# A change to a kernel

A Trainium2 kernel in raw Bass. Each change is traced through the code before it is run; then its result is given, and at the end why.

## The inputs

The reference program's inputs, by name, type and shape:

~~~text
x: float32 [1250, 768]
src: int32 [41250]
dst: int32 [41250]
L0_gnn_W_fc: float32 [64, 64]
L0_gnn_attn_l: float32 [12, 64]
L0_gnn_attn_r: float32 [12, 64]
L0_gnn_W_res: float32 [64, 64]
L0_mix_w_qkv: float32 [768, 2304]
L0_mix_w_proj: float32 [768, 768]
L0_mix_b_proj: float32 [768]
L0_ffn_Wg: float32 [3, 768]
L0_ffn_W1: float32 [3, 768, 384]
L0_ffn_b1: float32 [3, 384]
L0_ffn_W2: float32 [3, 384, 768]
L0_ffn_b2: float32 [3, 768]
L1_gnn_W: float32 [768, 768]
L1_gnn_b: float32 [768]
L1_mix_W_qkv: float32 [768, 2304]
L1_mix_b_qkv: float32 [2304]
L1_mix_W_proj: float32 [768, 768]
L1_mix_b_proj: float32 [768]
L1_ffn_ln1_g: float32 [768]
L1_ffn_ln1_b: float32 [768]
L1_ffn_qkv_w: float32 [768, 2304]
L1_ffn_qkv_b: float32 [2304]
L1_ffn_proj_w: float32 [768, 768]
L1_ffn_proj_b: float32 [768]
L1_ffn_ln2_g: float32 [768]
L1_ffn_ln2_b: float32 [768]
L1_ffn_gate_w: float32 [768, 8]
L1_ffn_w1: float32 [8, 768, 384]
L1_ffn_b1: float32 [8, 384]
L1_ffn_w2: float32 [8, 384, 768]
L1_ffn_b2: float32 [8, 768]
~~~

## The kernel

This version passes the check below. Parts that the changes do not touch are left out, as marked.

~~~python
from contextlib import ExitStack
import concourse.bass as bass
from concourse import mybir
F32 = mybir.dt.float32
F16 = mybir.dt.float16
F32R = mybir.dt.float32r
BF16 = mybir.dt.bfloat16
I32 = mybir.dt.int32
ALU = mybir.AluOpType
ACT = mybir.ActivationFunctionType
AX_X = mybir.AxisListType.X
P = 128
N = 1250
D = 768
KT = D // P
TT = 125
NT = N // TT
H = 12
E = 41250
# ... lines 20 to 23 left out
BIG = 3.0e38
# ... lines 25 to 48 left out
def stage_adjacency(nc, g, src, dst):
    g.new_stage()
    with ExitStack() as c:
# ... lines 52 to 64 left out
        before = g.sb(c, "before", [NT, NT], F32)
# ... lines 66 to 69 left out
        SLOTS = 2
# ... lines 71 to 82 left out
        used = g.sem("adj_onehots_used")
# ... lines 84 to 91 left out
        with nc.Block() as block:
# ... lines 93 to 99 left out
            def _(pool):
# ... lines 101 to 111 left out
                with pool.Fori(0, NT) as b:
                    pool.wait_ge(staged_s, b + 1)
                    pool.sem_inc(mask_turn, 1)
                    pool.tensor_scalar(no_edge_row, staged[:, :], 0.5, -BIG, ALU.is_lt, ALU.mult).then_inc(masked_s, 1)
                    pool.wait_ge(masked_s, b + 2)
                    pool.tensor_copy(g.no_edge[:, bass.ds(b, 1)].squeeze(1), no_edge_row).then_inc(mask_kept, 1)
                    pool.wait_ge(mask_kept, b + 1)
            @block.vector
            def _(dve):
# ... lines 121 to 138 left out
                dve.scalar_tensor_tensor(out=touches[:, :], in0=range_rows[:, 1], scalar=block_lo[:, 0:1],
                                         in1=touches[:, :], op0=ALU.is_ge, op1=ALU.mult).then_inc(vec, 1)
                dve.wait_ge(vec, 9)
                dve.tensor_tensor(range_rows[:, :, :], tile_idf[:, :, :], wide(touches[:, :], 2), ALU.mult).then_inc(vec, 1)
# ... lines 143 to 145 left out
                dve.tensor_scalar(first_last[:, 2:3], first_last[:, 1:2], -1.0, float(ES), ALU.mult, ALU.add).then_inc(cnt, 1)
# ... lines 147 to 160 left out
                dve.sem_inc(used, SLOTS)
                with dve.Fori(0, NT) as b:
# ... lines 163 to 165 left out
                    with dve.Fori(lo, hi) as i:
                        t = nc.s_assert_within(dve.snap(i + shift), 0, ES - 1)
                        slot = dve.snap(i % SLOTS)
                        dve.wait_ge(used, i + 1)
# ... lines 170 to 190 left out
            def _(pe):
# ... lines 192 to 205 left out
                with pe.Fori(0, NT) as b:
# ... lines 207 to 212 left out
                    with pe.Fori(lo, hi) as i:
# ... lines 214 to 220 left out
                        op.then_inc(used, 1)
# ... lines 222 to 262 left out
def stage_store(nc, g, out, add=None):
# ... lines 264 to 302 left out
def stage_norm(nc, g, name, src, dst, gamma=None, beta=None, acc=None):
    g.new_stage()
    with ExitStack() as c:
# ... lines 306 to 322 left out
        with nc.Block() as block:
            if gamma is not None:
# ... lines 325 to 329 left out
            def _(pe):
# ... lines 331 to 335 left out
                for n, (c0, w) in enumerate(CHUNKS):
                    total(n, lambda k: src[:, k, c0:c0 + w], n, summed)
# ... lines 338 to 341 left out
            def _(act):
                def to_mean(n):
# ... lines 344 to 347 left out
                    act.activation(mean[:, n % 2, 0:w], ps[n][:, 0:w], ACT.Copy, scale=1.0 / D).then_inc(meaned, 1)
                def to_square(n):
# ... lines 350 to 353 left out
                    act.activation(square[:, n % 2, :, 0:w], dst[:, :, c0:c0 + w], ACT.Square).then_inc(squared, 1)
                def to_std(n):
# ... lines 356 to 359 left out
                    act.activation(std[:, n % 2, 0:w], ps[3 + n][:, 0:w], ACT.Sqrt, bias=g.eps5[:, 0:1],
                                   scale=1.0 / D).then_inc(rooted, 1)
# ... lines 362 to 369 left out
                if gamma is not None:
                    act.wait_ge(gb_loaded, 32)
                    act.wait_ge(scaled, n_ch)
                    for k in range(KT):
                        act.activation(dst[:, k, :], dst[:, k, :], ACT.Identity, bias=gb[:, 1, k:k + 1], scale=gb[:, 0, k:k + 1])
            @block.vector
            def _(dve):
                if acc is not None:
                    dve.tensor_tensor(acc[:, :, :], acc[:, :, :], src[:, :, :], ALU.add).then_inc(acc_added, 1)
                    dve.wait_ge(acc_added, 1)
                for n, (c0, w) in enumerate(CHUNKS):
                    dve.wait_ge(meaned, n + 1)
                    dve.tensor_tensor(dst[:, :, c0:c0 + w], src[:, :, c0:c0 + w], wide(mean[:, n % 2, 0:w], KT),
                                      ALU.subtract).then_inc(centred, 1)
                for n, (c0, w) in enumerate(CHUNKS):
# ... lines 385 to 390 left out
                    dve.tensor_tensor(dst[:, :, c0:c0 + w], dst[:, :, c0:c0 + w], wide(rstd[:, n % 2, 0:w], KT),
                                      ALU.mult).then_inc(scaled, 1)
def stage_gat_project(nc, g, W):
    g.new_stage()
    with ExitStack() as c:
# ... lines 396 to 415 left out
        with nc.Block() as block:
# ... lines 417 to 421 left out
            def _(sp):
                sp.wait_ge(cleared, 2)
                for n, w in enumerate((W["L0_gnn_W_fc"], W["L0_gnn_W_res"])):
                    for h in range(2):
                        sp.dma_start(w_rows[64 * h:64 * h + 64, n, 64 * h:64 * h + 64], w).then_inc(loaded, 16)
                for n, a in enumerate((W["L0_gnn_attn_l"], W["L0_gnn_attn_r"])):
                    sp.dma_start(attn_rows[:, n], a.rearrange("(p h) e -> p (h e)", h=2)).then_inc(loaded, 16)
                sp.dma_start(g.counts_dram, g.counts_T[:, :, :]).then_inc(spilled, 16)
# ... lines 430 to 434 left out
            def _(pe):
# ... lines 436 to 445 left out
                for t in range(NT):
                    if t >= 3:
                        pe.wait_ge(ft_kept, t - 2)
                    for k in range(KT):
                        op = pe.matmul(ps[2 * (t % 3) + k // 3][0:TT, (k % 3) * (P + 4):(k % 3 + 1) * (P + 4)],
                                       g.y_T[:, k, t * TT:(t + 1) * TT], rhs[:, k], start=True, stop=True)
                    op.then_inc(projected, 1)
                for t in range(NT):
# ... lines 454 to 456 left out
                    pe.transpose(ps[6 + t % 2][0:H, 0:TT], g.a_cols[:, t, 0], g.ident[0:TT, 0:TT]).then_inc(a_turned, 1)
            @block.vector
            def _(dve):
# ... lines 460 to 470 left out
                for t in range(NT):
                    dve.wait_ge(projected, t + 1)
                    for h in range(2):
                        part = ps[2 * (t % 3) + h][0:TT, 0:3 * (P + 4)].rearrange("p (k j) -> p k j", k=3)
                        for n in range(2):
                            op = dve.tensor_copy(g.a_cols[:, t, n, 6 * h:6 * h + 6].rearrange("p (k j) -> p k j", k=3),
# ... lines 477 to 489 left out
def stage_gat_rows(nc, g):
    g.new_stage()
    with ExitStack() as c:
# ... lines 493 to 501 left out
        with nc.Block() as block:
# ... lines 503 to 508 left out
            def _(dve):
                a1, a2 = g.a_cols[:, :, 0], g.a_cols[:, :, 1]
                dve.tensor_tensor(e_sum[:, :, :], a2, g.a1_max[:, :, :], ALU.add).then_inc(chain, 1)
                dve.wait_ge(chain, 1)
                dve.scalar_tensor_tensor(out=e_max[:, :, :], in0=e_sum[:, :, :], scalar=0.2, in1=e_sum[:, :, :],
                                         op0=ALU.mult, op1=ALU.max).then_inc(chain, 1)
                dve.wait_ge(chain, 2)
                dve.tensor_tensor(uv[:, :, 0], a2, e_max[:, :, :], ALU.subtract).then_inc(chain, 1)
                dve.scalar_tensor_tensor(out=uv[:, :, 1], in0=a2, scalar=0.2, in1=e_max[:, :, :],
                                         op0=ALU.mult, op1=ALU.subtract).then_inc(chain, 1)
                dve.tensor_scalar(g.a1_fifth[:, :, :], a1, 0.2, None, ALU.mult).then_inc(chain, 1)
# ... lines 520 to 527 left out
                        pe.wait_ge(row_kept, t - 1)
                    pe.transpose(ps[t % 2][0:2 * H, 0:TT], uv[:, t].rearrange("p n h -> p (n h)"),
                                 g.ident[0:TT, 0:TT]).then_inc(turned, 1)
def stage_gat_attend(nc, g):
# ... lines 532 to 539 stand in the diff
        v_wide = g.sb(c, "v_wide", [TT, 2, N], F32)
        ft_one = g.sb(c, "ft_one", [TT, 2, NT, P], F32)
        ring = g.sb(c, "gat_ring", [TT, SLOTS, N], F32)
        den = g.sb(c, "gat_den", [P, N], F32)
        agg = g.sb(c, "gat_agg", [P, N], F32)
# ... lines 545 to 556 stand in the diff
        inv_s = g.sem("gata_inverted")
        mean_s = g.sem("gata_normed")
        res_s = g.sem("gata_residual")
        res_added = g.sem("gata_residual_added")
# ... lines 561 to 569 left out
        with nc.Block() as block:
            @block.sync
            def _(sp):
                for h in range(2):
                    for wide_t, o in ((u_wide, 0), (v_wide, H)):
                        sp.dma_start(wide_t[:, h], g.uv_dram[h + o:h + o + 1, :].partition_broadcast(TT)).then_inc(uv_loaded[h], 16)
                with sp.Fori(1, KT) as p:
                    for h in range(2):
                        sp.wait_ge(high_s, n2 * p - n2 + NT * (h + 1))
                        for wide_t, o in ((u_wide, 0), (v_wide, H)):
                            sp.dma_start(wide_t[:, h], g.uv_dram[bass.ds(p * 2 + h + o, 1), :].partition_broadcast(TT)).then_inc(uv_loaded[h], 16)
            @block.gpsimd
            def _(pool):
                def wait(sem, value):
                    pool.wait_ge(sem, value)
                    pool.sem_inc(pool_turn, 1)
                def load_ft(p, h):
                    ftp = g.ft[:, :, bass.ds(p, 1), :].squeeze(2)
                    pool.tensor_copy(ft_one[:, h, :, own[h]], ftp[:, :, own[h]]).then_inc(ft_s, 1)
                def body(p, q):
                    for i in range(n2):
                        if i == 0:
                            wait(used, n2 * p + SLOTS)
                            load_ft(p, 1)
# ... lines 594 to 602 stand in the diff
                load_ft(0, 0)
                pairs(pool, body)
            @block.scalar
            def _(act):
                act.sem_inc(taken, 2)
                def lower(p, i):
                    h, j = i // NT, i % NT
# ... lines 610 to 616 stand in the diff
                    for n, (c0, w) in enumerate(CHUNKS):
                        act.activation(den[own[h], c0:c0 + w], ps[3 * h + n][other[h], 0:w], ACT.Copy)
                        op = act.activation(agg[own[h], c0:c0 + w], ps[3 * h + n][own[h], 0:w], ACT.Copy)
                    op.then_inc(taken, 1)
# ... lines 621 to 631 stand in the diff
                    take(p, 0)
                pairs(act, body)
                take(KT - 1, 1)
            @block.vector
            def _(dve):
                dve.sem_inc(used, SLOTS)
# ... lines 638 to 645 left out
                def norm(q):
                    dve.wait_ge(inv_s, 3 * q + 3)
                    dve.tensor_tensor(agg[:, :], agg[:, :], den[:, :], ALU.mult).then_inc(mean_s, 1)
# ... lines 649 to 653 left out
                def add(q):
                    dve.wait_ge(res_added, 3 * q + 4)
                    xq = g.x_T[:, bass.ds(q, 1), :].squeeze(1)
                    dve.scalar_tensor_tensor(out=xq, in0=agg[:, :], scalar=0.0, in1=xq, op0=ALU.max, op1=ALU.add).then_inc(added, 1)
                def body(p, q):
# ... lines 659 to 678 stand in the diff
                            if i == 11:
                                norm(q)
                            if i in (12, 14, 17):
                                add_residual(q, {12: 0, 14: 1, 17: 2}[i])
# ... lines 683 to 692 left out
            def _(pe):
                def residual(q, n):
                    c0, w = CHUNKS[n]
                    pe.wait_ge(res_added, 3 * q + (2 if n == 2 else 1))
                    pe.matmul(ps[6 + n % 2][:, 0:w], g.w_res[:, :], g.y_T[:, bass.ds(q, 1), c0:c0 + w].squeeze(1),
                              start=True, stop=True).then_inc(res_s, 1)
                def body(p, q):
                    for i in range(n2):
                        h, j = i // NT, i % NT
# ... lines 702 to 711 stand in the diff
                        op.then_inc(used, 1)
                        if q is not None and i in (2, 12):
                            for n in ((0, 1) if i == 2 else (2,)):
# ... lines 715 to 719 left out
def project_T(pe, banks, w, src):
    for k in range(KT):
        for n, (c0, wd) in enumerate(CHUNKS):
            op = pe.matmul(banks[n][:, 0:wd], w[:, k], src[:, k, c0:c0 + wd], start=(k == 0), stop=(k == KT - 1))
    return op
def stage_mix0(nc, g, w_qkv, src, o_T, spare):
    g.new_stage()
    with ExitStack() as c:
# ... lines 728 to 768 left out
        n2 = 2 * NT
        with nc.Block() as block:
            @block.sync
            def _(sp):
                with sp.Fori(0, KT) as p:
                    sp.wait_ge(w_used, p + 1)
                    for n in range(3):
                        sp.dma_start(w[:, :, n], w_qkv.rearrange("(k f) (n m) -> f k n m", f=P, n=3)[:, :, n, bass.ds(p * P, P)]).then_inc(loaded, 16)
                    for h in range(2):
                        sp.wait_ge(maxed, n2 * p + 1)
                        sp.dma_start(a1_wide[:, h], g.a1_dram[bass.ds(2 * p + h, 1), :].partition_broadcast(TT)).then_inc(wide_s[h], 16)
# ... lines 780 to 786 left out
            def _(pe):
                pe.wait_ge(ones_s, 1)
                with pe.Fori(0, KT) as p:
                    pe.wait_ge(loaded, 48 * p + 48)
                    pe.wait_ge(taken, 3 * p + 1)
                    project_T(pe, ps[0:3], w[:, :, 0], src).then_inc(projected, 1)
                    for t in range(NT):
                        for kk in range(KT):
                            op = pe.matmul(ps[3 + t // 2][0:TT, (t % 2) * 256:(t % 2) * 256 + 256],
                                           src[:, kk, t * TT:(t + 1) * TT], w[:, kk, 1:3, :],
# ... lines 797 to 823 left out
            def _(dve):
                with dve.Fori(0, KT) as p:
                    def most(k0, k1):
                        for i in range(k0, k1):
# ... lines 828 to 830 left out
                            dve.wait_ge(maxed, n2 * p + i + 1)
                            dve.sem_inc(max_turn, 1)
                            dve.tensor_tensor_reduce(masked[:, :], a1_wide[:, h], g.no_edge[:, b], 1.0, -BIG,
# ... lines 834 to 854 left out
                    for n in range(2):
                        dve.tensor_tensor(kv[:, n], ps[3][:, n * P:(n + 1) * P], g.pair_mask[:, :], ALU.mult).then_inc(kv_s, 1)
                    most(17, n2)
                    dve.wait_ge(maxed, n2 * p + n2 + 1)
                    dve.tensor_copy(g.a1_max[:, :, bass.ds(2 * p, 2)], pair_max[:, :, :]).then_inc(max_kept, 1)
# ... lines 860 to 862 left out
                    for n, (c0, wd) in enumerate(CHUNKS):
                        dve.wait_ge(inv_s, 3 * p + n + 1)
                        op = dve.tensor_tensor(o_T[:, bass.ds(p, 1), c0:c0 + wd].squeeze(1), q_low[:, c0:c0 + wd], inv[:, c0:c0 + wd], ALU.mult)
                    op.then_inc(done, 1)
# ... lines 867 to 873 stand in the diff
        bias_sb = g.sb(c, f"{name}_bias", [P, mt], F32)
        bias_x = g.sb(c, f"{name}_bias_x", [P, mt], F32)
        t_sb = g.sb(c, f"{name}_t", [P, N], F32) if add_to is not None else None
        loaded = [g.sem(f"{name}_w_loaded{i}") for i in range(2)]
        bias_loaded = g.sem(f"{name}_bias_loaded")
        bias_s = g.sem(f"{name}_bias_scaled")
        summed = g.sem(f"{name}_summed")
# ... lines 881 to 886 stand in the diff
            def _(sp):
                if expert is None:
                    w_of, b_of = w, bias
                else:
                    e = sp.value_load(expert, min_val=0, max_val=w.shape[0] - 1)
                    w_of = w[bass.ds(e, 1)].squeeze(0)
                    b_of = bias[bass.ds(e, 1)].squeeze(0)
# ... lines 894 to 896 left out
                for m in range(1, mt):
# ... lines 898 to 900 left out
                if refill is not None:
                    sp.dma_start(*refill).then_inc(refilled, 16)
                    sp.wait_ge(refilled, 16)
            @block.tensor
            def _(pe):
                for m in range(mt):
# ... lines 907 to 909 left out
                    for k in range(kt):
                        for n, (c0, wd) in enumerate(CHUNKS):
                            op = pe.matmul(ps[3 * (m % 2) + n][:, 0:wd], w_sb[:, m % 2, k], src[:, k, c0:c0 + wd],
                                           start=(k == 0), stop=(k == kt - 1))
                    op.then_inc(summed, 1)
            @block.scalar
            def _(act):
                act.wait_ge(bias_loaded, 16)
                act.activation(bias_x[:, :], bias_sb[:, :], ACT.Copy, scale=scale).then_inc(bias_s, 1)
                act.wait_ge(bias_s, 1)
                for m in range(mt):
                    act.wait_ge(summed, m + 1)
                    if add_to is not None and m >= 1:
                        act.wait_ge(added, m)
                    for n, (c0, wd) in enumerate(CHUNKS):
# ... lines 925 to 930 stand in the diff
                    for m in range(mt):
                        dve.wait_ge(taken, m + 1)
                        if times is None:
                            op = dve.tensor_tensor(add_to[:, m], add_to[:, m], t_sb[:, :], ALU.add)
                        else:
# ... lines 936 to 941 stand in the diff
    with ExitStack() as c:
        wg = g.sb(c, "choose_wg", [P, KT, NE], F32)
        mean = g.sb(c, "choose_mean", [P, KT], F32)
        mean_wide = g.sb(c, "choose_mean_wide", [P, KT, P], F32)
# ... lines 946 to 950 left out
        exp_s = g.sem("choose_exp")
# ... lines 952 to 955 left out
        with nc.Block() as block:
# ... lines 957 to 961 left out
            def _(dve):
# ... lines 963 to 967 left out
                step(dve.tensor_reduce(mean[:, :], src[:, :, :], AX_X, ALU.add))
                dve.tensor_scalar(mean_wide[:, :, :], mean[:, :].unsqueeze(2).broadcast_to([P, KT, P]), 1.0 / N, None,
                                  ALU.mult).then_inc(mean_s, 1)
                dve.wait_ge(logits, 1)
                dve.tensor_reduce(s[:, top], ps[0][:, 0:NE], AX_X, ALU.max, negate=True).then_inc(top_s, 1)
                dve.wait_ge(exp_s, 1)
                step(dve.reciprocal(s[:, inv], s[:, total]))
                step(dve.tensor_scalar(s[:, prob], s[:, exps], s[:, inv], None, ALU.mult))
# ... lines 976 to 979 left out
                step(dve.scalar_tensor_tensor(out=s[:, nof], in0=s[:, is2], scalar=2.0, in1=s[:, is1], op0=ALU.mult, op1=ALU.max))
                dve.tensor_copy(expert, s[:, nof])
            @block.scalar
            def _(act):
                act.wait_ge(top_s, 1)
                act.activation(s[:, exps], ps[0][:, 0:NE], ACT.Exp, bias=s[:, top], accum_out=s[:, total]).then_inc(exp_s, 1)
# ... lines 986 to 992 left out
def stage_gcn(nc, g, w_gcn, bias, src, x_T):
    g.new_stage()
    HALF = D // 2
    with ExitStack() as c:
# ... lines 997 to 1016 left out
        with nc.Block() as block:
            @block.sync
            def _(sp):
                for i in range(2):
                    sp.dma_start(w[:, i], w_gcn.rearrange("(k f) m -> f k m", f=P)[:, :, i * HALF:(i + 1) * HALF]).then_inc(loaded, 16)
                sp.dma_start(bias_sb[:, :], bias.rearrange("(m f) -> f m", f=P), allow_slow_non_contiguous=True).then_inc(loaded, 16)
            @block.tensor
            def _(pe):
                pe.wait_ge(looped, NT)
                for n, (c0, wd) in enumerate(CHUNKS):
                    for j in range(NT):
                        op = pe.matmul(ps[n][:, 0:wd], g.ones[0:TT, :], g.counts_T[:, j, c0:c0 + wd], start=(j == 0), stop=(j == NT - 1))
# ... lines 1029 to 1034 left out
                for i in range(2 * NT):
# ... lines 1036 to 1038 left out
                    for k in range(KT):
                        op = pe.matmul(ps[4 + i % 4][0:TT, 0:HALF], src[:, k, t * TT:(t + 1) * TT], w[:, i // NT, k],
# ... lines 1041 to 1043 left out
                for m in range(KT):
                    if m >= 2:
                        pe.wait_ge(scaled, m - 1)
                    for j in range(NT):
                        for n, (c0, wd) in enumerate(CHUNKS):
                            op = pe.matmul(ps[3 * (m % 2) + n][:, 0:wd], h[:, j, m * P:(m + 1) * P], g.counts_T[:, j, c0:c0 + wd],
# ... lines 1050 to 1052 left out
            def _(act):
# ... lines 1054 to 1057 left out
                for i in range(2 * NT):
                    t, half = i % NT, i // NT
                    act.wait_ge(projected, i + 1)
                    act.activation(h[:, t, half * HALF:(half + 1) * HALF], ps[4 + i % 4][0:TT, 0:HALF], ACT.Copy,
                                   scale=norm_cols[:, t:t + 1]).then_inc(h_s, 1)
            @block.vector
            def _(dve):
                for j in range(NT):
                    own = g.counts_T[:, j, j * TT:(j + 1) * TT]
# ... lines 1067 to 1074 left out
                for m in range(KT):
# ... lines 1076 to 1078 left out
                    for n, (c0, wd) in enumerate(CHUNKS):
                        op = dve.tensor_tensor(t_sb[:, m % 2, c0:c0 + wd], ps[3 * (m % 2) + n][:, 0:wd], norm[:, c0:c0 + wd], ALU.mult)
# ... lines 1081 to 1084 left out
def stage_mix1(nc, g, w_qkv, b_qkv, src, o_T):
    g.new_stage()
    EPS = 1e-6
    with ExitStack() as c:
# ... lines 1089 to 1137 left out
        with nc.Block() as block:
            @block.vector
            def _(dve):
                def keep_kv(p, b):
# ... lines 1142 to 1147 left out
                    dve.tensor_tensor(v_two[:, bass.ds(slot, 1), 2 * b:2 * b + 2].squeeze(1), kvb[:, :, 1], wide(bias_kv[:, 1], 2),
# ... lines 1149 to 1241 left out
            def _(sp):
                def load(sem, p, parts):
                    for n in parts:
                        sp.dma_start(w[:, :, n], w_qkv.rearrange("(k f) (n m) -> f k n m", f=P, n=3)[:, :, n, bass.ds(p * P, P)]).then_inc(sem, 16)
                def load_bias(p):
                    for n in range(2):
                        sp.dma_start(bias_kv[:, n], b_qkv.rearrange("(n m) -> n m", n=3)[n + 1:n + 2, bass.ds(p * P, P)].partition_broadcast(TT)).then_inc(kv_bias_loaded, 16)
# ... lines 1249 to 1264 left out
            def _(pe):
                def project_q(p):
                    pe.wait_ge(wq_loaded, 16 * p + 16)
                    project_T(pe, ps[0:3], w[:, :, 0], src).then_inc(q_projected, 1)
# ... lines 1269 to 1335 left out
            def _(act):
# ... lines 1337 to 1341 left out
                def body(p, more):
# ... lines 1343 to 1350 left out
                    for i, (c0, wd) in enumerate(CHUNKS):
                        act.wait_ge(pe_s, 15 * p + PE_OF[f"cons{i}"])
                        act.activation(alloc[:, c0:c0 + wd], ps[RING[i]][:, 0:wd], ACT.Sigmoid, bias=eps[:, 0:1]).then_inc(act_s, 1)
# ... lines 1354 to 1359 left out
def stage_attention(nc, g, w_qkv, b_qkv, src, o_T):
# ... lines 1361 to 1365 left out
    with ExitStack() as c:
# ... lines 1367 to 1407 left out
        with nc.Block() as block:
            @block.sync
            def _(sp):
                sp.dma_start(bias_qk[:, :, :], b_qkv[0:2 * D].rearrange("(n m f) -> f n m", f=P, n=2), allow_slow_non_contiguous=True).then_inc(bias_loaded, 16)
                with sp.Fori(0, KT) as p:
                    sp.wait_ge(w_used, p + 1)
                    for n in range(3):
                        sp.dma_start(w[:, :, n], w_qkv.rearrange("(k f) (n m) -> f k n m", f=P, n=3)[:, :, n, bass.ds(p * P, P)]).then_inc(loaded, 16)
                    sp.wait_ge(v_s, 3 * p + 1)
                    sp.dma_start(bias_v[:, :, :].rearrange("p h e -> p (h e)"),
                                 b_qkv.rearrange("(n m) -> n m", n=3)[2:3, bass.ds(p * P, P)].partition_broadcast(TT)).then_inc(v_bias_loaded, 16)
# ... lines 1419 to 1438 left out
            def _(pe):
                pe.wait_ge(filled, 9)
                with pe.Fori(0, KT) as p:
                    pe.wait_ge(loaded, 48 * p + 48)
                    pe.wait_ge(exped, CH * p + NC)
                    project_T(pe, ps[3:6], w[:, :, 0], src).then_inc(projected, 1)
                    pe.wait_ge(taken, 2 * p + 1)
                    project_T(pe, ps[0:3], w[:, :, 1], src).then_inc(projected, 1)
# ... lines 1447 to 1490 left out
                    AHEAD = 4
# ... lines 1492 to 1516 left out
            def _(act):
# ... lines 1518 to 1520 left out
                with act.Fori(0, KT) as p:
                    for i, (to, b0) in enumerate(((q_a, 3), (k_a, 0))):
                        act.wait_ge(projected, 5 * p + i + 1)
                        for n, (c0, wd) in enumerate(CHUNKS):
                            for h in range(2):
                                op = act.activation(to[own[h], h, c0:c0 + wd], ps[b0 + n][own[h], 0:wd], ACT.Identity,
                                                    bias=bias_qk[own[h], i, bass.ds(p, 1)])
# ... lines 1528 to 1534 left out
                    for i in range(STEPS):
                        act.wait_ge(summed, STEPS * p + i + 1)
                        for n, (c0, wd) in enumerate(CHUNKS):
                            act.wait_ge(scored, CH * p + NC * i + n + 1)
                            act.activation(prob[:, i % 2, c0:c0 + wd], ps[3 + n][0:TT, 0:wd], ACT.Exp, scale=0.125).then_inc(exped, 1)
# ... lines 1540 to 1543 left out
            def _(dve):
# ... lines 1545 to 1550 left out
                with dve.Fori(0, KT) as p:
# ... lines 1552 to 1576 left out
                    def shift(h):
# ... lines 1578 to 1580 left out
                        dve.tensor_tensor(q_b[shift_rows[h], h].rearrange("p (t n) -> p t n", n=TT), wide(ps[6][0:NT, 0:TT], NT),
                                          block_mask[:, :, :], ALU.mult).then_inc(shifts, 1)
                    def finish(h):
# ... lines 1584 to 1586 left out
                        dve.tensor_tensor(o_T[own[h], bass.ds(p, 1), :].squeeze(1), raw[own[h], h], inv[own[h], :], ALU.mult).then_inc(done, 1)
# ... lines 1588 to 1600 left out
def stage_gates(nc, g, gate_w, b2, src, z_T, y_high, y_low):
    g.new_stage()
    NE = 8
    with ExitStack() as c:
# ... lines 1605 to 1609 left out
        lower = g.sb(c, "gates_lower", [TT, NE, NE], F32)
# ... lines 1611 to 1627 left out
        high_s = g.sem("gates_y_high")
        ps = g.psum
        with nc.Block() as block:
# ... lines 1631 to 1638 left out
            def _(pool):
                pool.memset(lower[:, :, :], 1.0).then_inc(lower_s, 1)
# ... lines 1641 to 1664 left out
            def _(act):
                for k in range(KT):
                    act.activation(y_high[:, k], src[:, k], ACT.Copy).then_inc(high_s, 1)
# ... lines 1668 to 1670 left out
            def _(dve):
# ... lines 1672 to 1676 left out
                for k in range(KT):
                    dve.wait_ge(high_s, k + 1)
# ... lines 1679 to 1688 left out
                step(dve.tensor_tensor(equal[:, :, :, :], equal[:, :, :, :], lower[:, :, :].unsqueeze(1).broadcast_to([TT, NT, NE, NE]), ALU.mult))
# ... lines 1690 to 1692 left out
                step(dve.scalar_tensor_tensor(out=diff[:, :, :], in0=rank[:, :, :], scalar=2.0, in1=diff[:, :, :], op0=ALU.is_lt, op1=ALU.mult))
                step(dve.tensor_reduce(top[:, :, 1:2], diff[:, :, :], AX_X, ALU.add))
                step(dve.reciprocal(top[:, :, 2:3], top[:, :, 1:2]))
                dve.tensor_tensor(gate[:, :, :], diff[:, :, :], top[:, :, 2:3].broadcast_to([TT, NT, NE]), ALU.mult).then_inc(gated, 1)
# ... lines 1697 to 1704 left out
def stage_experts(nc, g, w1, b1, w2, y_high, y_low, spare, acc):
    g.new_stage()
    NE, HT = 8, 3
    with ExitStack() as c:
# ... lines 1709 to 1738 left out
        with nc.Block() as block:
            @block.sync
            def _(sp):
# ... lines 1742 to 1745 left out
                with sp.Fori(1, NE) as e:
                    sp.wait_ge(w1_low, e)
                    sp.dma_start(w1_raw, w1_v[:, bass.ds(e, 1)].squeeze(1)).then_inc(w1_loaded, 16)
                    sp.wait_ge(w2_low, e)
                    sp.dma_start(w2_raw, w2_v[:, bass.ds(e, 1)].squeeze(1)).then_inc(w2_loaded, 16)
                    sp.wait_ge(gated, HT * e)
                    sp.dma_start(gate, g.gates_dram[bass.ds(e, 1), :].partition_broadcast(P)).then_inc(gate_loaded, 16)
# ... lines 1753 to 1766 left out
            def _(pe):
                def products(banks, hl, k_tiles, cols, right, chunks, sem):
# ... lines 1769 to 1775 left out
                    if sem is not None:
# ... lines 1777 to 1779 left out
                def second(e):
# ... lines 1781 to 1783 left out
                    for m in range(KT):
# ... lines 1785 to 1787 left out
                        if DOWN_BANKS[m] is not Z:
# ... lines 1789 to 1814 left out
            def _(act):
                def high_of(hl, raw, loaded, e, last_used, sem):
                    act.wait_ge(loaded, 16 * e + 16)
                    if last_used is not None:
                        act.wait_ge(*last_used)
                    act.activation(hl[:, 0], raw, ACT.Copy).then_inc(sem, 1)
                def gelu(e, m):
                    act.wait_ge(up, HT * e + m + 1)
                    act.wait_ge(hid_low, HT * e + m + 1)
                    for n, (c0, wd) in enumerate(CHUNKS):
                        op = act.activation(hid[:, m, c0:c0 + wd], ps[UP_BANKS[m][n]][:, 0:wd], ACT.Gelu,
                                            bias=b1_sb[:, bass.ds(e, 1), m:m + 1].squeeze(1))
# ... lines 1827 to 1848 left out
            def _(dve):
# ... lines 1850 to 1852 left out
                def body(e):
                    dve.wait_ge(gate_loaded, 16 * e + 16)
                    for m in range(HT):
                        dve.wait_ge(made, HT * e + m + 1)
                        dve.tensor_tensor(hid[:, m], hid[:, m], gate, ALU.mult).then_inc(gated, 1)
# ... lines 1858 to 1869 left out
class Ground:
    def __init__(self, nc, ctx):
# ... lines 1872 to 1878 left out
        self.no_edge = None
    def sb(self, ctx, name, shape, dt):
        return ctx.enter_context(self.nc.sbuf_tensor(name, shape, dt))
    def sem(self, name):
        s = self.nc.alloc_semaphore(name)
        self.stage_sems.append(s)
        return s
# ... lines 1886 to 1892 left out
def program(nc, x, src, dst, W, out, until=None):
    with ExitStack() as ctx:
# ... lines 1895 to 1897 left out
        g.y_T = g.sb(ctx, "y_T", [P, KT, N], F32)
        counts_memory, gat_memory, no_edge_memory = (ctx.enter_context(ExitStack()) for _ in range(3))
        counts = g.sb(counts_memory, "counts_T", [P, NT, N], F32)
        g.counts_T = counts[0:TT]
        g.ft = g.sb(gat_memory, "ft", [TT, NT, KT, P], F32)
        g.a_cols = g.sb(gat_memory, "a_cols", [TT, NT, 2, H], F32)
        g.a1_fifth = g.sb(gat_memory, "a1_fifth", [TT, NT, H], F32)
# ... lines 1905 to 1910 stand in the diff
        stage_norm(nc, g, "ln0", g.x_T, g.y_T)
        if until == "ln0":
            g.x_T = g.y_T
            return stage_store(nc, g, out)
        g.a1_dram = nc.dram_tensor("a1_rows_dram", (H, N), F32).ap()
        g.uv_dram = nc.dram_tensor("uv_rows_dram", (2 * H, N), F32).ap()
        stage_gat_project(nc, g, W)
        with ExitStack() as c:
# ... lines 1919 to 1925 stand in the diff
        gat_memory.close()
        if until in ('gat', 'mix0'):
            return stage_store(nc, g, out)
        stage_norm(nc, g, "ln1", g.x_T, g.y_T)
        with ExitStack() as c:
            weight = g.sb(c, "ffn0_weight", [P, 1], F32)
# ... lines 1932 to 1938 stand in the diff
            return stage_store(nc, g, out)
        stage_norm(nc, g, "ln2", g.x_T, g.y_T)
        stage_gcn(nc, g, W["L1_gnn_W"], W["L1_gnn_b"], g.y_T, g.x_T)
        if until == "gcn":
            return stage_store(nc, g, out)
        counts_memory.close()
        with ExitStack() as c:
            o_T = g.sb(c, "o_T1", [P, KT, N], F32)
            stage_mix1(nc, g, W["L1_mix_W_qkv"], W["L1_mix_b_qkv"], g.y_T, o_T)
            stage_linear(nc, g, "mix1_proj", W["L1_mix_W_proj"], W["L1_mix_b_proj"], o_T, KT, KT, ACT.Sigmoid, add_to=g.x_T, scale=2.0)
        if until == "mix1":
            return stage_store(nc, g, out)
        z_T = g.y_T
        stage_norm(nc, g, "ln3", g.x_T, z_T)
        with ExitStack() as c:
            o_T = g.sb(c, "o_T2", [P, KT, N], F32)
            with ExitStack() as c2:
                zn_T = g.sb(c2, "zn_T", [P, KT, N], F32)
                stage_norm(nc, g, "ln4", z_T, zn_T, W["L1_ffn_ln1_g"], W["L1_ffn_ln1_b"])
                stage_attention(nc, g, W["L1_ffn_qkv_w"], W["L1_ffn_qkv_b"], zn_T, o_T)
            stage_linear(nc, g, "att_proj", W["L1_ffn_proj_w"], W["L1_ffn_proj_b"], o_T, KT, KT, ACT.Identity, add_to=z_T)
        stage_norm(nc, g, "ln5", z_T, z_T, W["L1_ffn_ln2_g"], W["L1_ffn_ln2_b"], acc=g.x_T)
# ... lines 1961 to 1963 left out
        stage_gates(nc, g, W["L1_ffn_gate_w"], W["L1_ffn_b2"], g.y_T, g.x_T, y_high, y_low)
        stage_experts(nc, g, W["L1_ffn_w1"], W["L1_ffn_b1"], W["L1_ffn_w2"], y_high, y_low,
                      g.y_T[:, :, :].rearrange("p k n -> p (k n)"), g.x_T)
        stage_store(nc, g, out)
_INS = ['x', 'src', 'dst', 'L0_gnn_W_fc', 'L0_gnn_attn_l', 'L0_gnn_attn_r', 'L0_gnn_W_res', 'L0_mix_w_qkv', 'L0_mix_w_proj', 'L0_mix_b_proj', 'L0_ffn_Wg', 'L0_ffn_W1', 'L0_ffn_b1', 'L0_ffn_W2', 'L0_ffn_b2', 'L1_gnn_W', 'L1_gnn_b', 'L1_mix_W_qkv', 'L1_mix_b_qkv', 'L1_mix_W_proj', 'L1_mix_b_proj', 'L1_ffn_ln1_g', 'L1_ffn_ln1_b', 'L1_ffn_qkv_w', 'L1_ffn_qkv_b', 'L1_ffn_proj_w', 'L1_ffn_proj_b', 'L1_ffn_ln2_g', 'L1_ffn_ln2_b', 'L1_ffn_gate_w', 'L1_ffn_w1', 'L1_ffn_b1', 'L1_ffn_w2', 'L1_ffn_b2']
def kernel(**inputs):
# ... lines 1970 to 1974 left out
    arrays, W = {}, {}
    for name in _INS:
        a = _np.ascontiguousarray(inputs[name])
        arrays[f"in_{name}_dram"] = a
        W[name] = nc.dram_tensor(f"in_{name}_dram", a.shape, _mybir.dt.from_np(a.dtype), kind="ExternalInput").ap()
    out = nc.dram_tensor("out_0_dram", (N, D), F32, kind="ExternalOutput").ap()
    program(nc, W["x"], W["src"], W["dst"], W, out)
    r = _run(nc, [arrays], core_ids=[0])
    return r.results[0]["out_0_dram"]
~~~

## The check

Each version is built for the chip and then run in the instruction-level simulator with its race detector on. The run must end, and the outputs must be finite and agree with the reference within bounds. A version can fail by a data race, a semaphore race, a deadlock, NaN or inf, wrong values, a read of memory that it has not written, or a refusal by the build. The simulator fills memory that was never written with NaN and refuses most reads of bytes that still belong to an earlier tile. The race detector takes semaphore waits and drains, with what follows from them, as order. Queue order serves between TensorE's matmuls and transposes, except in the row-tile case below; on another engine it does not order a compute instruction's write after an earlier compute instruction's read, whatever the distance. It also counts as data races, when nothing orders them, two engines on one PSUM bank and 32-partition quadrant, reads included; two matmuls from different row tiles of one tiling mode into one bank and quadrant; and two Pool instructions in which different Q7 cores both read or both write the same 16 partitions, the cores being counted from each operand's start partition. A wait on an engine's compute instruction covers its earlier compute instructions. Most reads of SBUF or PSUM bytes last written under another tensor's name are refused, padding included.

## Change 1, to the kernel above

~~~diff
--- before.py
+++ after.py
@@ -532,8 +532,10 @@
     g.new_stage()
     SLOTS = 5
     n2 = 2 * NT
-    WEIGHED_BY_DVE = [i for i in range(n2) if i % 5 in (0, 2)]
-    WEIGHED_BY_POOL = [i for i in range(n2) if i not in WEIGHED_BY_DVE]
+    BY_DVE = [i for i in range(n2) if i % 10 in (0, 5)]
+    BY_POOL = [i for i in range(n2) if i not in BY_DVE]
+    LOW_BY_DVE = [i for i in range(n2) if i % 10 in (2, 7)]
+    LOW_BY_ACT = [i for i in range(n2) if i not in LOW_BY_DVE]
     assert n2 % SLOTS == 0
     with ExitStack() as c:
         u_wide = g.sb(c, "u_wide", [TT, 2, N], F32)
@@ -545,12 +547,11 @@
         ones_s = g.sem("gata_ones")
         uv_loaded = [g.sem(f"gata_uv{i}") for i in range(2)]
         ft_s = g.sem("gata_ft")
-        low_s = g.sem("gata_low")
-        raised = g.sem("gata_raised")
+        low_act, low_dve = g.sem("gata_low_by_act"), g.sem("gata_low_by_dve")
         high_s = g.sem("gata_high")
         exp_s = g.sem("gata_exp")
-        prob_pool = g.sem("gata_prob_by_pool")
-        prob_dve = g.sem("gata_prob_by_dve")
+        log_pool = g.sem("gata_log_by_pool")
+        log_dve = g.sem("gata_log_by_dve")
         used = g.sem("gata_used")
         taken = g.sem("gata_taken")
         clamped = g.sem("gata_clamped")
@@ -594,9 +595,9 @@
                         if i == NT + 5:
                             wait(used, n2 * p + NT + SLOTS)
                             load_ft(nc.gpsimd.snap((p + 1) % KT) if q is not None else 1, 0)
-                        if i in WEIGHED_BY_POOL:
-                            wait(exp_s, n2 * p + i + 1)
-                            pool.tensor_tensor(ring[:, i % SLOTS], ring[:, i % SLOTS], g.counts_T[:, i % NT], ALU.mult).then_inc(prob_pool, 1)
+                        if i in BY_POOL:
+                            wait(high_s, n2 * p + i + 1)
+                            pool.tensor_tensor(ring[:, i % SLOTS], ring[:, i % SLOTS], g.counts_T[:, i % NT], ALU.add).then_inc(log_pool, 1)
                 pool.memset(ft_one[:, 0, :, other[0]], 1.0).then_inc(ones_s, 1)
                 pool.wait_ge(ones_s, 1)
                 pool.memset(ft_one[:, 1, :, other[1]], 1.0).then_inc(ones_s, 1)
@@ -610,7 +611,7 @@
                     act.wait_ge(uv_loaded[h], 32 * p + 32)
                     act.wait_ge(used, n2 * p + i + 1)
                     act.activation(ring[:, i % SLOTS], v_wide[:, h], ACT.Identity,
-                                   bias=g.a1_fifth[:, j, bass.ds(2 * p + h, 1)]).then_inc(low_s, 1)
+                                   bias=g.a1_fifth[:, j, bass.ds(2 * p + h, 1)]).then_inc(low_act, 1)
                 def take(p, h):
                     act.wait_ge(used, n2 * p + NT * (h + 1) + SLOTS)
                     act.wait_ge(added, p + 1)
@@ -621,11 +622,15 @@
                 def body(p, q):
                     AHEAD = 2
                     for i in range(AHEAD):
-                        lower(p, i)
+                        if i in LOW_BY_ACT:
+                            lower(p, i)
                     for i in range(n2):
-                        act.wait_ge(high_s, n2 * p + i + 1)
+                        if i in BY_DVE:
+                            act.wait_ge(log_dve, len(BY_DVE) * p + BY_DVE.index(i) + 1)
+                        else:
+                            act.wait_ge(log_pool, len(BY_POOL) * p + BY_POOL.index(i) + 1)
                         act.activation(ring[:, i % SLOTS], ring[:, i % SLOTS], ACT.Exp).then_inc(exp_s, 1)
-                        if i + AHEAD < n2:
+                        if i + AHEAD in LOW_BY_ACT:
                             lower(p, i + AHEAD)
                         if i == 3 and q is not None:
                             take(q, 1)
@@ -659,20 +664,19 @@
                     for i in range(n2):
                         h, j = i // NT, i % NT
                         dve.wait_ge(uv_loaded[h], 32 * p + 32)
-                        dve.wait_ge(low_s, n2 * p + i + 1)
-                        op = dve.scalar_tensor_tensor(out=ring[:, i % SLOTS], in0=u_wide[:, h],
-                                                      scalar=g.a_cols[:, j, 0, bass.ds(2 * p + h, 1)],
-                                                      in1=ring[:, i % SLOTS], op0=ALU.add, op1=ALU.max)
-                        if i in WEIGHED_BY_DVE:
-                            op.then_inc(high_s, 1)
+                        if i in LOW_BY_DVE:
+                            dve.wait_ge(used, n2 * p + i + 1)
+                            dve.tensor_scalar(ring[:, i % SLOTS], v_wide[:, h], g.a1_fifth[:, j, bass.ds(2 * p + h, 1)], None,
+                                              ALU.add).then_inc(low_dve, 1)
+                            dve.wait_ge(low_dve, len(LOW_BY_DVE) * p + LOW_BY_DVE.index(i) + 1)
                         else:
-                            op.then_inc(raised, 1)
-                            dve.wait_ge(raised, len(WEIGHED_BY_POOL) * p + WEIGHED_BY_POOL.index(i) + 1)
-                            dve.tensor_scalar(ring[:, i % SLOTS], ring[:, i % SLOTS], 0.0, None, ALU.min).then_inc(high_s, 1)
-                        if i - 2 in WEIGHED_BY_DVE:
-                            dve.wait_ge(exp_s, n2 * p + i - 1)
-                            dve.scalar_tensor_tensor(out=ring[:, (i - 2) % SLOTS], in0=ring[:, (i - 2) % SLOTS], scalar=1.0,
-                                                     in1=g.counts_T[:, (i - 2) % NT], op0=ALU.min, op1=ALU.mult).then_inc(prob_dve, 1)
+                            dve.wait_ge(low_act, len(LOW_BY_ACT) * p + LOW_BY_ACT.index(i) + 1)
+                        dve.scalar_tensor_tensor(out=ring[:, i % SLOTS], in0=u_wide[:, h],
+                                                 scalar=g.a_cols[:, j, 0, bass.ds(2 * p + h, 1)],
+                                                 in1=ring[:, i % SLOTS], op0=ALU.add, op1=ALU.max).then_inc(high_s, 1)
+                        if i in BY_DVE:
+                            dve.wait_ge(high_s, n2 * p + i + 1)
+                            dve.tensor_tensor(ring[:, i % SLOTS], ring[:, i % SLOTS], g.counts_T[:, j], ALU.add).then_inc(log_dve, 1)
                         if q is not None:
                             if i in (5, 7, 9):
                                 invert(q, (i - 5) // 2)
@@ -702,10 +706,7 @@
                         if j == 0:
                             pe.wait_ge(taken, 2 * p + h + 1)
                             pe.wait_ge(ft_s, 2 * p + h + 1)
-                        if i in WEIGHED_BY_DVE:
-                            pe.wait_ge(prob_dve, len(WEIGHED_BY_DVE) * p + WEIGHED_BY_DVE.index(i) + 1)
-                        else:
-                            pe.wait_ge(prob_pool, len(WEIGHED_BY_POOL) * p + WEIGHED_BY_POOL.index(i) + 1)
+                        pe.wait_ge(exp_s, n2 * p + i + 1)
                         for n, (c0, w) in enumerate(CHUNKS):
                             op = pe.matmul(ps[3 * h + n][:, 0:w], ft_one[:, h, j], ring[:, i % SLOTS, c0:c0 + w],
                                            start=(j == 0), stop=(j == NT - 1))
@@ -867,7 +868,8 @@
                     dve.wait_ge(max_kept, p + 1)
                     dve.wait_ge(done, p + 1)
                     dve.sem_inc(max_turn, 1)
-def stage_linear(nc, g, name, w, bias, src, kt, mt, func, dst=None, add_to=None, scale=1.0, times=None, expert=None, refill=None):
+def stage_linear(nc, g, name, w, bias, src, kt, mt, func, dst=None, add_to=None, scale=1.0, times=None, expert=None, refill=None,
+                 logs=None):
     g.new_stage()
     with ExitStack() as c:
         w_sb = g.sb(c, f"{name}_w", [P, 2, kt, P], F32)
@@ -881,6 +883,7 @@
         taken = g.sem(f"{name}_taken")
         added = g.sem(f"{name}_added")
         refilled = g.sem(f"{name}_refilled")
+        raised, logged, signed, joined = (g.sem(f"{name}_{x}") for x in ("raised", "logged", "signed", "joined"))
         ps = g.psum
         with nc.Block() as block:
             @block.sync
@@ -925,6 +928,10 @@
                         out = dst[:, m, c0:c0 + wd] if add_to is None else t_sb[:, c0:c0 + wd]
                         op = act.activation(out, ps[3 * (m % 2) + n][:, 0:wd], func, bias=bias_x[:, m:m + 1], scale=scale)
                     op.then_inc(taken, 1)
+                    if logs is not None and m >= 1:
+                        for j in (2 * m - 2, 2 * m - 1):
+                            act.wait_ge(raised, j + 1)
+                            act.activation(logs[:, j % 5], logs[:, j % 5], ACT.Ln).then_inc(logged, 1)
             if add_to is not None:
                 @block.vector
                 def _(dve):
@@ -936,6 +943,21 @@
                             op = dve.scalar_tensor_tensor(out=add_to[:, m], in0=t_sb[:, :], scalar=times,
                                                           in1=add_to[:, m], op0=ALU.mult, op1=ALU.add)
                         op.then_inc(added, 1)
+                        if logs is None or m == 0:
+                            continue
+                        counts = refill[0]
+                        for j in (2 * m - 2, 2 * m - 1):
+                            dve.wait_ge(refilled, 16)
+                            if j >= 5:
+                                dve.wait_ge(joined, j - 4)
+                            dve.tensor_scalar(logs[:, j % 5], counts[:, j], 0.5, None, ALU.max).then_inc(raised, 1)
+                        for j in (2 * m - 2, 2 * m - 1):
+                            dve.wait_ge(raised, j + 1)
+                            dve.tensor_scalar(counts[:, j], counts[:, j], -0.5, BIG, ALU.add, ALU.mult).then_inc(signed, 1)
+                        for j in (2 * m - 2, 2 * m - 1):
+                            dve.wait_ge(logged, j + 1)
+                            dve.wait_ge(signed, j + 1)
+                            dve.tensor_tensor(counts[:, j], counts[:, j], logs[:, j % 5], ALU.min).then_inc(joined, 1)
 def stage_choose(nc, g, w_gate, src, weight, expert):
     g.new_stage()
     NE = 3
@@ -1905,6 +1927,7 @@
         g.w_res = g.sb(gat_memory, "w_res", [P, P], F32)
         g.a1_max = g.sb(gat_memory, "a1_max", [TT, NT, H], F32)
         g.no_edge = g.sb(no_edge_memory, "no_edge", [TT, NT, N], BF16)
+        no_edge_flat = g.no_edge[:, :, :].rearrange("p j n -> p (j n)")
         g.counts_dram = nc.dram_tensor("counts_dram", (TT, NT * N), F32).ap().rearrange("p (j n) -> p j n", j=NT)
         stage_adjacency(nc, g, src, dst)
         stage_load(nc, g, x)
@@ -1919,7 +1942,7 @@
             o_T = g.sb(c, "o_T", [P, KT, N], F32)
             stage_mix0(nc, g, W["L0_mix_w_qkv"], g.y_T, o_T, counts[:, :, :].rearrange("p j n -> p (j n)"))
             stage_linear(nc, g, "mix0_proj", W["L0_mix_w_proj"], W["L0_mix_b_proj"], o_T, KT, KT, ACT.Identity, add_to=g.x_T,
-                         refill=(g.counts_T[:, :, :], g.counts_dram))
+                         refill=(g.counts_T, g.counts_dram), logs=no_edge_flat[:, 0:5 * 2 * N].bitcast(F32).rearrange("p (j n) -> p j n", j=5))
         no_edge_memory.close()
         stage_gat_rows(nc, g)
         stage_gat_attend(nc, g)
@@ -1932,7 +1955,8 @@
             expert = g.sb(c, "ffn0_expert", [P, 1], I32)
             hid_T = g.sb(c, "ffn0_hid_T", [P, 3, N], F32)
             stage_choose(nc, g, W["L0_ffn_Wg"], g.y_T, weight[:, :], expert[:, :])
-            stage_linear(nc, g, "ffn0_up", W["L0_ffn_W1"], W["L0_ffn_b1"], g.y_T, KT, 3, ACT.Gelu, dst=hid_T, expert=expert[0:1, 0:1])
+            stage_linear(nc, g, "ffn0_up", W["L0_ffn_W1"], W["L0_ffn_b1"], g.y_T, KT, 3, ACT.Gelu, dst=hid_T, expert=expert[0:1, 0:1],
+                         refill=(g.counts_T, g.counts_dram))
             stage_linear(nc, g, "ffn0_down", W["L0_ffn_W2"], W["L0_ffn_b2"], hid_T, 3, KT, ACT.Identity, add_to=g.x_T,
                          times=weight[:, 0:1], expert=expert[0:1, 0:1])
         if until == "ffn0":
~~~

### Trace

1. Hunks in order.
 - Attend head: new index lists `BY_DVE`, `BY_POOL`, `LOW_BY_DVE`, `LOW_BY_ACT`.
 - Semaphores: `low_s`, `raised`, `prob_pool`, `prob_dve` become `low_act`, `low_dve`, `log_pool`, `log_dve`.
 - Pool: adds `g.counts_T` to the ring slot after `high_s`, before the exponential.
 - ACT: `lower` increments `low_act`; Exp waits for the log semaphores; `lower` is skipped for the DVE's items.
 - DVE: makes some lows, raises all items, adds logs for four of them.
 - PE: waits for `exp_s`.
 - `stage_linear`: parameter `logs`, four semaphores, an ACT Ln, three DVE passes over `counts`.
 - `program`: `no_edge_flat`, `logs` passed to mix0_proj, and a second refill of `counts_T` in ffn0_up.

2. Index lists with n2 = 20. `BY_DVE` = 0, 5, 10, 15 (slot 0). `BY_POOL` has 16 items. `LOW_BY_DVE` = 2, 7, 12, 17 (slot 2). `LOW_BY_ACT` has 16. ACT issues lows 0, 1, then i+2 after each Exp; i+2 = 20 and 21 are in no list. The order of increments of `low_act` is the list's order, so the wait `len(LOW_BY_ACT) * p + LOW_BY_ACT.index(i) + 1` meets exactly its item: p=0, i=3 waits 3, and lows 0, 1, 3 give 3. For p=5, i=19 the wait is 80+16 = 96, the last.

3. Can a ring slot be overwritten early? DVE at i=7, p=0 waits `used` 8, that is 5 seeded plus PE items 0, 1, 2. Item 2 was the last user of slot 2, and PE's `exp_s` wait follows Exp, which follows the log add, which follows the raise. ACT's `lower` has the same `used` wait. Within an item, `dve.wait_ge(low_dve, ...)` and `dve.wait_ge(high_s, n2 * p + i + 1)` separate the DVE's own steps. Each overwrite has a chain of semaphores behind it.

4. Are the wide tiles reloaded too soon, now that DVE reads `v_wide`? SP waits `high_s` at `n2 * p - n2 + NT * (h + 1)`; for p=1, h=0 that is 10. `high_s` is incremented once per item by the raise, so 10 covers DVE's lows 2 and 7 as earlier instructions, and ACT's lows through the `low_act` waits. DVE waits `uv_loaded[h]` first.

5. Does a cycle arise from the DVE's new wait on `used`? At i=12 it needs PE item 7, whose Exp needs log 7 and raise 7, all earlier. ACT's `take(q, 1)` at i=3 needs `used` 20p+5, all of the previous pair, which does not depend on the present DVE item. The `take(p, 0)` stands after the loop by its indentation and needs `added` from the DVE; all lows were issued by Exp 17, so DVE can reach its add. At i=17 DVE needs PE item 12, whose `op.then_inc(used, 1)` precedes the residual wait. Pool at i=15 needs PE item 9, already logged. Pool's first wait in a pair, 20p+5, needs only older items. No cycle in the printed lines; the end of DVE's body is left out.

6. mix0_proj: is `refilled` reachable while DVE waits for it at m=1? The DMA is issued after SP's weight loop. The exact waits of that loop and of PE's bank reuse are left out; with two weight slots the load of m=5 would need product m=3, which would need the banks taken at m=1. ACT increments `taken` to 2 before `if logs is not None and m >= 1:`, so the wait for `raised` comes after it. On the printed lines the refill can go out.

7. ACT and DVE handshake. m=1: ACT waits `raised` 1, 2; DVE adds, raises j=0, 1, signs them, waits `logged` 1, 2, joins. DVE then waits `taken` 3, which ACT gives at m=2 after its Lns and after `added` 2, already reached. m=5 treats j=8, 9, so all ten tiles are covered. j=5 at m=3 reuses slot 0 after `joined` 1; four joins are then past. The signing of `counts[:, j]` waits for `raised` j+1, so the earlier read is ordered, and the join waits for both `logged` and `signed`.

8. `logs` space: `no_edge` is [125, 10, 1250] BF16, 25000 bytes a partition; five rows of 1250 float32 are 25000 bytes. It is written by `raised` under the same tensor before any read, and `no_edge_memory.close()` follows the stage. Its last readers are in mix0, an earlier stage.

9. Are raw counts restored where needed? `counts_dram` was filled from the raw counts in `stage_gat_project`. ffn0_up refills `g.counts_T` after attend; gcn reads it later. SP waits 16 inside the stage. That reader sees counts again.

10. Values of `counts[:, j], -0.5, BIG, ALU.add, ALU.mult` with BIG = 3.0e38. Count 0: -1.5e38. Count 1: +1.5e38. Count 2: 1.5 × 3.0e38 = 4.5e38. Float32 ends near 3.403e38, so the result is +inf. The Trainium skill gives the VectorE's compute as FP32 internal and names no saturation for this multiply.

11. Can a count of 2 occur? `counts_T` is a sum of one-hot products over E = 41250 edges, so it holds multiplicities; the change's own Ln(max(counts, 0.5)) has a purpose beyond a mask only where counts exceed 1. There are 1250 × 1250 = 1562500 cells. If edges are drawn at random, repeated pairs number about 41250² / 2 / 1562500 = 544. The inputs are not printed, but repeats are the likely case.

12. Does the inf survive? The join takes `ALU.min` with Ln(2) = 0.693, so the stored value is finite, and the final output would not carry it. Yet `signed` writes inf to SBUF and the join reads it, which is an inf on the way.

13. Remaining numbers. Non-edges: the score plus -1.5e38 gives Exp 0. A destination with no edge would have scores near 6e37, and 6e37 - 1.5e38 = -9e37, still 0. Edges: exp(score + ln c) equals c·exp(score), and the score is at most about zero by `e_max`. No wrong value follows, and Exp does not overflow.

14. Weighing. Synchronisation, slots, aliasing and restored counts close on the printed lines. The one fault found is the overflow of (count - 0.5) × 3.0e38 at any repeated edge, written by the DVE in mix0_proj before the join removes it. Its weight rests on repeats in the input and on an intermediate inf counting as a failure. If that is tolerated, the riskiest access is the DVE's low in slot 2, closed by its `used` wait. The forecast is an inf on the way.

Verdict before the run: it produces NaN or inf (chance of passing: 42 in 100).

### Result

The version produced NaN or inf.

~~~text
NonfiniteError: counts_T has 53 nonfinite elements, 0.03392%
~~~

## Trying a fix

Steps 10 to 12 found this fault. The 53 nonfinite elements, 0.03392%, imply 156250 cells, one 125 by 1250 tile of `counts_T`, near one tenth of step 11's 544. A repair must keep each `signed` value finite for any count and the logarithm intact.

~~~diff
--- before.py
+++ after.py
@@ -954,9 +954,9 @@
                         for j in (2 * m - 2, 2 * m - 1):
                             dve.wait_ge(raised, j + 1)
-                            dve.tensor_scalar(counts[:, j], counts[:, j], -0.5, BIG, ALU.add, ALU.mult).then_inc(signed, 1)
+                            dve.tensor_scalar(counts[:, j], counts[:, j], 0.5, -BIG, ALU.is_lt, ALU.mult).then_inc(signed, 1)
                         for j in (2 * m - 2, 2 * m - 1):
                             dve.wait_ge(logged, j + 1)
                             dve.wait_ge(signed, j + 1)
-                            dve.tensor_tensor(counts[:, j], counts[:, j], logs[:, j % 5], ALU.min).then_inc(joined, 1)
+                            dve.tensor_tensor(counts[:, j], counts[:, j], logs[:, j % 5], ALU.add).then_inc(joined, 1)
 def stage_choose(nc, g, w_gate, src, weight, expert):
     g.new_stage()
~~~

The comparison gives 0 or 1, so `signed` holds only zero or -3.0e38 whatever the multiplicity. Adding the logarithm leaves ln(c) on edges and about -3.0e38 elsewhere. Even a score of 6e37 then stays at -2.4e38, whose Exp is 0. Space, waits and semaphore counts are unchanged. The remaining risk is a later fault in the attend stage that the stop in mix0_proj hid; its printed waits close, which favours a pass. Chance of passing: 84 in 100.

The patched version passed the check.

The run confirms the repair: no inf arises and the later stages pass, in the simulator only, as the patched version was not run on a chip. It cures the fault, since a comparison bounds the mask for every count. The two edits were tested only together; they belong together, because `ALU.min` with a mask of 0 would lose ln(c) for repeated edges. No wait was added, nothing of the change is given up, and no other printed line shows the slip.

## Why change 1 failed

The rule is float32's range, applied also to an intermediate value that a later instruction reads, here the join, and not only to the final one: this check demands finite buffers on the way, as its message shows. Before the change `counts_T` entered the attend stage as a plain factor after Exp, and the printed mask of `no_edge_row` multiplied `-BIG` by the 0 or 1 of `ALU.is_lt`.

On a chip (not run) the next DVE pass of the failing version, `ALU.min` with the logarithm, would by arithmetic replace +inf with a finite value, so likely only the checker objects. The Trainium skill's page on VectorE gives its compute as FP32.

The trace in hindsight. Step 10 decided it, and step 12 followed the inf into the write. Step 11 rested on unprinted inputs; the result settles that repeats occur and that an intermediate inf fails the check. Step 6 rested on left-out waits of the weight loop, and step 5 on the unseen end of the DVE's body; the patched version, which keeps those lines, passed. Step 13's margin for a destination without edges grows with the patch: a non-edge now adds about -3.0e38 in place of -1.5e38, which still exceeds 6e37 in size.

To carry over. When a mask is made by scaling data with a constant near float32's limit, multiply out the largest data value and not only 0 and 1, even if the next instruction clamps the result, because this check rejects an inf on the way.
